# First token group of phase A: rebalancing layer-norm tile statistics and the first router copy between ScalarE and VectorE, and dropping the PE filler matmuls

A Trainium2 kernel in raw Bass, reviewed for correctness before it was run.

## The reference

~~~python
import numpy as np
import jax
import jax.numpy as jnp
def _softmax(x, axis=-1):
    return jax.nn.softmax(x, axis=axis)
def _gelu(x):
    return jax.nn.gelu(x, approximate=True)
def _silu(x):
    return jax.nn.silu(x)
def _sigmoid(x):
    return jax.nn.sigmoid(x)
def _layernorm(x, axis=-1, eps=1e-05):
    m = jnp.mean(x, axis=axis, keepdims=True)
    v = jnp.var(x, axis=axis, keepdims=True)
    return (x - m) / jnp.sqrt(v + eps)
def _scatter_add(tgt, idx, src, axis=0):
    return tgt.at[idx].add(src)
def _segment_sum(src, seg, n):
    return jax.ops.segment_sum(src, seg, n)
kernel_name = 'mk_prb_d1_jaxref_r2_013e1a'
def setup_inputs(seed: int=0):
    np.random.seed(seed)
    _w = jnp.asarray
    def _L0_attn_setup():
        import jax, jax.numpy as jnp
        import numpy as np
        H = 2048
        D = H // 4
        key = jax.random.key(seed)
        k1, k2, k3, k4, k5 = jax.random.split(key, 5)
        x = jax.random.normal(k1, (4, 2048, H), dtype=jnp.float32)
        s_in = 1.0 / np.sqrt(H)
        Wqkv = jax.random.normal(k2, (H, 3 * D), dtype=jnp.float32) * s_in
        bqkv = jax.random.normal(k3, (3 * D,), dtype=jnp.float32) * 0.01
        Wo = jax.random.normal(k4, (D, H), dtype=jnp.float32) * (1.0 / np.sqrt(D))
        bo = jax.random.normal(k5, (H,), dtype=jnp.float32) * 0.01
        return {'x': x, 'Wqkv': Wqkv, 'bqkv': bqkv, 'Wo': Wo, 'bo': bo}
    _L0_attn_in = _L0_attn_setup()
    def _L0_ffn_setup():
        import jax, jax.numpy as jnp
        import numpy as np
        IN_F = 2048
        OUT_F = 2048
        RANK = 8
        NUM_EXPERTS = 64
        TOP_K = 16
        ROUTER_DIM = 16
        ALPHA = 32
        SCALING = ALPHA / TOP_K
        BOTTLENECK = NUM_EXPERTS * RANK
        key = jax.random.key(seed)
        ks = jax.random.split(key, 5)
        x = jax.random.normal(ks[0], (4, 2048, IN_F), dtype=jnp.float32)
        bound_a = float(np.sqrt(6.0 / IN_F))
        A_w = jax.random.uniform(ks[1], (BOTTLENECK, IN_F), jnp.float32, -bound_a, bound_a)
        B_w = jax.random.normal(ks[2], (OUT_F, BOTTLENECK), dtype=jnp.float32) * 0.02
        Wq_w = jax.random.normal(ks[3], (ROUTER_DIM, IN_F), dtype=jnp.float32) * 0.02
        keys = jax.random.normal(ks[4], (NUM_EXPERTS, ROUTER_DIM), dtype=jnp.float32) * 0.01
        return {'x': x, 'A_w': A_w, 'B_w': B_w, 'Wq_w': Wq_w, 'keys': keys}
    _L0_ffn_in = _L0_ffn_setup()
    _d = {'L0_attn_x': _L0_attn_in['x'], 'L0_attn_Wqkv': _L0_attn_in['Wqkv'], 'L0_attn_bqkv': _L0_attn_in['bqkv'], 'L0_attn_Wo': _L0_attn_in['Wo'], 'L0_attn_bo': _L0_attn_in['bo'], 'L0_ffn_A_w': _L0_ffn_in['A_w'], 'L0_ffn_B_w': _L0_ffn_in['B_w'], 'L0_ffn_Wq_w': _L0_ffn_in['Wq_w'], 'L0_ffn_keys': _L0_ffn_in['keys']}
    _x0 = _d['L0_attn_x']
    _d['L0_attn_x'] = jax.random.normal(jax.random.fold_in(jax.random.key(seed), 1), (2, 2048, 2048), dtype=_x0.dtype)
    del _x0
    return _d
def reference(L0_attn_x, L0_attn_Wqkv, L0_attn_bqkv, L0_attn_Wo, L0_attn_bo, L0_ffn_A_w, L0_ffn_B_w, L0_ffn_Wq_w, L0_ffn_keys):
    def _L0_attn_ref(x, Wqkv, bqkv, Wo, bo):
        import jax, jax.numpy as jnp
        import numpy as np
        H = 2048
        D = H // 4
        B, S, C = x.shape
        d = C // 4
        qkv = jnp.einsum('bsc,cf->bsf', x, Wqkv) + bqkv
        qkv = qkv.reshape(B, S, 3, d)
        q, k, v = (qkv[:, :, 0], qkv[:, :, 1], qkv[:, :, 2])
        scale = 1.0 / jnp.sqrt(jnp.float32(d)).astype(x.dtype)
        attn = jnp.einsum('bqd,bkd->bqk', q, k) * scale
        attn = jax.nn.softmax(attn, axis=-1)
        out = jnp.einsum('bqk,bkd->bqd', attn, v)
        return jnp.einsum('bqd,dc->bqc', out, Wo) + bo
    def _L0_ffn_ref(x, A_w, B_w, Wq_w, keys):
        import jax, jax.numpy as jnp
        import numpy as np
        IN_F = 2048
        OUT_F = 2048
        RANK = 8
        NUM_EXPERTS = 64
        TOP_K = 16
        ROUTER_DIM = 16
        ALPHA = 32
        SCALING = ALPHA / TOP_K
        BOTTLENECK = NUM_EXPERTS * RANK
        q = jnp.einsum('bsd,rd->bsr', x, Wq_w)
        scores = jnp.einsum('bsr,er->bse', q, keys)
        top_vals, top_idx = jax.lax.top_k(scores, TOP_K)
        top_w = jax.nn.softmax(top_vals, axis=-1)
        gate = jnp.sum(jax.nn.one_hot(top_idx, NUM_EXPERTS, dtype=top_w.dtype) * top_w[..., None], axis=-2)
        z = jnp.einsum('bsd,nd->bsn', x, A_w)
        z = z.reshape(*z.shape[:-1], NUM_EXPERTS, RANK)
        z_gated = (z * gate[..., None]).reshape(*z.shape[:-2], BOTTLENECK)
        out = jnp.einsum('bsn,on->bso', z_gated, B_w) * SCALING
        return out
    x = L0_attn_x
    xn = _layernorm(x, axis=-1)
    x = x + _L0_attn_ref(xn, L0_attn_Wqkv, L0_attn_bqkv, L0_attn_Wo, L0_attn_bo) + _L0_ffn_ref(xn, L0_ffn_A_w, L0_ffn_B_w, L0_ffn_Wq_w, L0_ffn_keys)
    return x
_drawn_inputs = setup_inputs
def setup_inputs(seed=0):
    import zlib
    import numpy as np
    out = dict(_drawn_inputs(seed))
    spreads = {}
    factors = {'L0_attn_bqkv': 5.802, 'L0_attn_bo': 5.737}
    for name, (base, spread) in spreads.items():
        noise = np.random.default_rng([zlib.crc32(name.encode()), seed]).standard_normal(out[name].shape)
        drawn = base * np.exp(spread * noise) if base else spread * noise
        out[name] = jnp.asarray(drawn.astype(out[name].dtype))
    for name, factor in factors.items():
        out[name] = (out[name] * factor).astype(out[name].dtype)
    return out
~~~

## The kernel before

This version passed the check below.

Parts that the change does not touch are left out, as marked.

~~~python
from contextlib import ExitStack
import concourse.bass as bass
from concourse import mybir
ALU = mybir.AluOpType
ACT = mybir.ActivationFunctionType
F32 = mybir.dt.float32
F32R = mybir.dt.float32r
AX = mybir.AxisListType
P = 128
BANKS = 8
W = 512
LOWEST = -3.0e38
def static(v):
    return isinstance(v, int)
def wait(engine, sem, value):
    if static(value) and value <= 0:
        return
    engine.wait_ge(sem, value)
class Chain:
    def __init__(self, engine, sem, base):
        self.engine, self.sem, self.base, self.n = engine, sem, base, 0
    def step(self, instruction):
# ... lines 23 to 29 left out
def layer_kernel(nc, x, xT, W_blocks, b_cols, Wo, bo, B_T, WqT, keysT, out):
    T, C = x.shape
    D = Wo.shape[0]
    NE, RD = keysT.shape[1], keysT.shape[0]
    RANK = D // NE
    NB = 2
    S = T // NB
    KT = C // P
    TG = 1024
    NG = T // TG
    QG = 512
    NQ = T // QG
    KEYT = S // P
    DT = D // P
    assert D == W and KT == 16 and KEYT == 16 and DT == 4 and NG == 4
    k_scr = nc.dram_tensor("k_scratch", [D, T], F32, kind="Internal").ap()
    q_scr = nc.dram_tensor("q_scratch", [D, T], F32, kind="Internal").ap()
    z_scr = nc.dram_tensor("z_scratch", [T, D], F32, kind="Internal").ap()
    v_scr = nc.dram_tensor("v_scratch", [T, D], F32, kind="Internal").ap()
    stat_scr = nc.dram_tensor("stat_scratch", [NG, 2, TG], F32, kind="Internal").ap()
    split_scr = nc.dram_tensor("split_scratch", [60, 2, P, 2 * W], F32, kind="Internal").ap()
    t_scr = nc.dram_tensor("t_scratch", [4, 2, C // 2, W], F32, kind="Internal").ap()
    with ExitStack() as whole:
        def sb(name, shape, dt=F32):
            return whole.enter_context(nc.sbuf_tensor(name, shape, dt))
        psum = whole.enter_context(nc.psum_tensor("psum", [P, BANKS, W], F32))
        common = {
            "ident": sb("ident", [P, P]),
            "ones": sb("ones", [P, P]),
            "b_col": sb("b_col", [P, 3 * D // P]),
        }
        ahead = Programs()
        with ExitStack() as a_memory:
            first = phase_a(nc, a_memory, whole, psum, common, x, xT, W_blocks, b_cols, WqT, keysT, Wo, B_T,
                            k_scr, q_scr, z_scr, v_scr, split_scr, stat_scr, t_scr, ahead, T, C, D, NE, RD, RANK, KT, TG, NG)
        second = phase_b(nc, whole, psum, common, first, ahead, x, Wo, bo, B_T, k_scr, q_scr, z_scr, v_scr, split_scr, out,
                         T, C, D, S, QG, NQ, KEYT, DT)
# ... lines 67 to 89 left out
ORDER = [("x11", "b11"), ("x12", "b21"), ("x12", "b22"), ("x21", "t3"), ("x22", "t4"), ("x22", "t2"), ("x11", "t1")]
CHAINED = (1, 4, 6)
SPLIT_TILES = 32
AHEAD_AT = [(5, 1), (5, 3), (5, 5), (5, 7), (6, 1)]
def out_home(w, i):
    return SPLIT_TILES + w * 14 + i
X12_AT = (3, 3)
T_FROM = {3: 2, 5: 3, 6: 5}
SUMMED = {2: "t3", 3: "t2", 4: "t4", 5: "t1"}
BIAS = [[4, 5, 0, 1], [6, 7, 2, 3]]
STATS_AT = [(1, 1), (1, 2), (1, 5), (2, 1), (2, 2), (2, 3), (2, 5), (2, 6)]
STATS0_AT = [(1, 1), (1, 2), (1, 5), (1, 6), (1, 7), (2, 1), (2, 2), (2, 3)]
NORM_AT = [(4, 1), (4, 2), (4, 3), (4, 5), (5, 1), (5, 2), (5, 3), (5, 5), (6, 1), (6, 2), (6, 3), (6, 6)]
NORM = [(b, p) for b in (1, 2, 0, 3) for p in range(4)]
NORM0 = [(0, 0), (0, 1), (0, 2), (0, 3), (1, 0), (1, 1), (1, 2), (1, 3),
         (2, 0), (3, 0), (2, 1), (3, 1), (2, 2), (3, 2), (2, 3), (3, 3)]
NORM1_AT = [(4, 3), (4, 4), (4, 5), (4, 6), (5, 2), (5, 5), (5, 7), (6, 1), (6, 2), (6, 3), (6, 4), (6, 5)]
NORM1 = [(1, 0), (1, 1), (1, 2), (1, 3), (2, 0), (2, 1), (2, 2), (0, 0), (0, 1), (0, 2), (0, 3), (2, 3),
         (3, 0), (3, 1), (3, 2), (3, 3)]
MIX0_AT = [(0, 6), (0, 7), (1, 0), (1, 1), (1, 2), (1, 3), (1, 4), (1, 5), (1, 6)]
MIX0 = [((2, 0),), ((3, 0), "s3"), ("s4", (2, 1)), ((3, 1), "s3"), ("s4", (2, 2)), ((3, 2), "s3"), ("s4", (2, 3)),
        ((3, 3), "s3"), ("s4",)]
OWN_AT = {(0, 0): 4, (0, 1): 5, (0, 2): 6, (0, 3): 7}
OWN = [2, 4, 5, 6, 7]
OWN0 = [0, 1, 3]
X_BLOCK = {"x11": 0, "x12": 1, "x21": 2, "x22": 3}
W_INPUT = {"b11": 0, "b12": 1, "b21": 2, "b22": 3}
W_SUM = {"t1": 0, "t3": 1, "t4": 2, "t2": 3}
C11, C21, C22, C12 = range(4)
PIECES = ("b21", "b22", "b11", "b12")
OUT_PARTS = [("b21", 2), ("b22", 5), ("b11", 0), ("t3", 1), ("t2", 4), ("t4", 3), ("t1", 6)]
OUT_PIECE = {"b21": "b21", "b22": "b22", "b11": "b11", "t3": "b12", "t2": "b11", "t4": "b21", "t1": "b22"}
OUT_SUMS = {3: ("b22", "b12"), 4: ("b12", "b11"), 5: ("b21", "b11"), 6: ("b22", "b11")}
def phase_a(nc, memory, whole, psum, common, x, xT, W_blocks, b_cols, WqT, keysT, Wo, B_T,
            k_scr, q_scr, z_scr, v_scr, split_scr, stat_scr, t_scr, ahead, T, C, D, NE, RD, RANK, KT, TG, NG):
    NTOK = TG // P
    HT = NTOK // 2
    HK = KT // 2
    NI = len(ORDER)
    PART = HK // 2
    IPI = 2 * PART
    IPG = NI * IPI
    SPG = NI * PART
    RAW = 2
    M_R = 72
    EPS = 1e-5
    HALF_W = D // 2
    HE = NE // 2
    EVA, EVD = 16, 48
    TILE_STEPS = 5
    RSTD_STEPS = 4
    GATE_STEPS = 4 * HT + 6
    STAT_STEPS = 5
    def sb(name, shape, dt=F32):
        return memory.enter_context(nc.sbuf_tensor(name, shape, dt))
    def sem(name):
        return whole.enter_context(nc.semaphore(name))
    ident, ones, b_col = (common[n] for n in ("ident", "ones", "b_col"))
    xb = sb("xb", [P, 4, HK, W])
    mean_rstd = sb("mean_rstd", [P, 2, TG])
# ... lines 150 to 155 left out
    part = sb("part", [P, 3, 2 * HT, W])
    score = sb("score", [P, NTOK, NE])
    left = sb("left", [P, HT, NE])
    rq = sb("rq", [2 * RD, 2, W])
    wq = sb("wq", [P, KT, M_R], F32R)
    wq_raw = sb("wq_raw", [P, KT, RD])
    keys2 = sb("keys2", [2 * RD, NE])
    stats = sb("stats", [P, 4, 6])
    total = sb("total", [P, NTOK])
    less_mean = sb("less_mean", [P, NTOK])
    squares = sb("squares", [P, NTOK])
    mv_square = sb("mv", [P, 32])
    mv = mv_square[:, 0:2 * NTOK].rearrange("p (a j) -> p a j", a=2)
    mv_turned = sb("mv_turned", [P, 32])
    var = sb("var", [P, NTOK])
    std = sb("std", [P, NTOK])
    rs0 = sb("rs0", [P, NTOK])
    rs1 = sb("rs1", [P, NTOK])
    rs2 = sb("rs2", [P, NTOK])
# ... lines 175 to 241 left out
    NPARTS = len(OUT_PARTS)
    UNITS = 2 * (D // P)
# ... lines 244 to 263 left out
    def t_block(name, s):
        return t_scr[W_SUM[name], s // PART, s % PART * 2 * P:(s % PART + 1) * 2 * P, :].rearrange(
            "(a p) w -> p a w", p=P)
    def first_rows(j):
        source = (rows[:, 0, :], part[:, 0, 0:4, :].rearrange("p a c -> p (a c)"),
                  part[:, 0, 4:8, :].rearrange("p a c -> p (a c)"), xb[:, 3, 0:4, :].rearrange("p a c -> p (a c)"))
        return source[j]
    def own_rows(j):
        source = (rows[:, 1, :], part[:, 1, 0:4, :].rearrange("p a c -> p (a c)"),
                  part[:, 1, 4:8, :].rearrange("p a c -> p (a c)"), part[:, 2, 0:4, :].rearrange("p a c -> p (a c)"))
# ... lines 274 to 287 left out
    EV_D = {(2, 0): 0, (2, 1): 4, (3, 0): 8, (3, 1): 12, (4, 0): 16, (4, 1): 20, (5, 0): 24, (5, 1): 28,
            (6, 0): 32, (6, 1): 40}
    EV_A = {(0, 0): 0, (0, 1): 4, (1, 0): 8, (1, 1): 12}
# ... lines 291 to 308 left out
    HOME = {C11: 1, C21: 0, C22: 1, C12: 2}
# ... lines 310 to 314 left out
    def sync(sp):
        def load_w(g, idx, s):
            n = item(g, idx, s)
            if static(g) and g == 0:
# ... lines 319 to 325 left out
                if idx == 4:
                    source = w_block("b21", s // PART, s % PART)
                    sp.dma_start(w_raw[:, s % RAW], source).then_inc(s_raw[s % RAW], 16)
                    return
            else:
# ... lines 331 to 357 left out
        def constants():
            sp.dma_start(wq_raw[:].rearrange("p k r -> p (k r)"), WqT).then_inc(s_const, 16)
            sp.dma_start(keys2[0:RD, :], keysT).then_inc(s_const, 16)
            sp.dma_start(keys2[RD:2 * RD, :], keysT).then_inc(s_const, 16)
            sp.dma_start(b_col[:], b_cols).then_inc(s_const, 16)
        constants()
        sp.wait_ge(s_row0[1], 16)
        load_w(0, 0, 0)
        sp.wait_ge(s_row0[2], 16)
        load_w(0, 0, 1)
        def body(g, more):
# ... lines 369 to 436 left out
    def scalar(act):
# ... lines 438 to 489 left out
        def own_load(j):
            act.dma_start(own_rows(j), x[j * P:(j + 1) * P, :]).then_inc(s_row0[j - HT], 16)
        def rows_load(g, j):
            act.dma_start(rows[:, j % 2, :], x[bass.ds(g * TG + j * P, P), :]).then_inc(s_rows[j % 2], 16)
        def moments(g, j):
            col = slice(j, j + 1)
            if static(g) and g == 0:
                tile = first_rows(j) if j < HT else own_rows(j)
                chain = Chain(act, s_moments, OWN.index(j) * STAT_STEPS)
                act.wait_ge(s_row0[j % HT], 16 * (j // HT + 1))
            else:
                tile = rows[:, j % 2, :]
# ... lines 502 to 512 left out
        def store_stats(g):
            act.wait_ge(s_turned, g + 1)
            for q in range(4):
                act.dma_start(stat_scr[bass.ds(g, 1)].rearrange("o a (j q r) -> q (o a j) r", q=4, r=32)[q],
                              mv_turned[32 * q:32 * q + 2 * NTOK, :]).then_inc(s_mst, 16)
        def broadcast_stats(g):
            act.wait_ge(s_mst, 64 * (g + 1))
            for a in range(2):
                act.dma_start(mean_rstd[:, a, :], stat_scr[bass.ds(g, 1), a, :].to_broadcast([P, NTOK * P])
                              ).then_inc(s_mld, 16)
        def broadcast_own():
# ... lines 524 to 526 left out
        for j in range(HT):
            act.dma_start(first_rows(j), x[j * P:(j + 1) * P, :]).then_inc(s_row0[j], 16)
        for p in range(PART):
            x_load(0, 0, p)
        act.wait_ge(s_ones, 1)
        nc.scalar.activation(std[:, 0:1], ones[:, 0:1], ACT.Sqrt).then_inc(s_std, 1)
        act.wait_ge(s_const, 64)
        act.wait_ge(s_wq, 1)
        nc.scalar.activation(wq[:, :, 0:RD], wq_raw[:], ACT.Copy).then_inc(s_wq, 1)
        act.wait_ge(s_tiles, 1)
        own_load(HT)
        moments(0, OWN[0])
        square_roots(1, slice(0, HT))
        act.wait_ge(s_tiles, 2)
        own_load(HT + 1)
        for a in range(2):
            act.wait_ge(s_spread, a + 1)
            nc.scalar.activation(mean_rstd[:, a, 0:W], psum[:, 6 + a, :], ACT.Copy).then_inc(s_stat0, 1)
            if a == 0:
                split_weights(0, 0, 0)
                own_load(HT + OWN[0])
                act.wait_ge(s_tiles, 3)
                own_load(HT + 3)
# ... lines 550 to 553 left out
        def body(g, more):
            first = static(g) and g == 0
            for idx in range(NI):
                for s in range(IPI):
                    if s + 1 < IPI:
                        split_weights(g, idx, s + 1)
                    elif idx + 1 < NI:
                        split_weights(g, idx + 1, 0)
                    elif more:
                        split_weights(g + 1, 0, 0)
                    if first and idx == 0:
                        if s < 3:
                            split_x(0, 0, s + 1)
                    elif s == 0:
                        split_x(g, idx, PART - 1)
                    if s > PART and idx + 1 < NI:
                        split_x(g, idx + 1, s - PART - 1)
                    elif s > PART and more:
                        split_x(g + 1, 0, s - PART - 1)
                    if first and (idx, s) in OWN_AT:
                        moments(0, OWN_AT[idx, s])
                    if idx == 0 and s == PART - 1 and not first:
                        act.wait_ge(s_rq, g * 4 + 1)
                        nc.scalar.activation(rq[:, 0, :], psum[0:2 * RD, 4, :], ACT.Copy).then_inc(s_rqA, 1)
                    if idx == 0 and s == PART:
                        take_p1_kq(g)
                    if idx == 1 and s == 0:
                        take_p1_zv(g)
                    if idx == 1 and s == PART:
                        take_c11_kq(g)
                    if idx == 2 and s == 0:
                        take_c11_zv(g)
                    if idx in (2, 5) and s == 2:
                        h = idx // 5
                        act.wait_ge(s_score, 2 * g + h + 1)
                        wait(act, s_gated, g * 4 * HT)
                        nc.scalar.activation(score[:, h * HT:(h + 1) * HT, :].rearrange("p j e -> p (j e)"),
                                             psum[:, 5, 0:HT * NE], ACT.Copy).then_inc(s_sc, 1)
                    if not more and idx == NI - 1:
                        ahead.scalar(act, s)
                    if not more:
                        out_high(idx * IPI + s)
                    if idx in (2, 5) and s == IPI - 1:
# ... lines 597 to 600 left out
                    if first and idx == 0:
                        if s == 4:
                            square_roots(2, slice(HT, NTOK))
                        if s == 5:
                            store_stats(0)
                        if s == 6:
                            broadcast_own()
                    if more:
# ... lines 609 to 612 left out
                        if (idx, s) in stats_at:
                            j = stats_at.index((idx, s))
                            moments(g + 1, j)
                            if j + 2 < NTOK:
                                rows_load(g + 1, j + 2)
                        if (idx, s) == ((2, 5) if first else (3, 2)):
                            square_roots(g + 3, slice(0, NTOK))
                        if (idx, s) == ((2, 7) if first else (3, 4)):
                            store_stats(g + 1)
                        if (idx, s) == ((3, 1) if first else (3, 7)):
                            act.wait_ge(s_xn[3], (g + 1) * PART)
                            broadcast_stats(g + 1)
                        if (idx, s) == (3, 7) and not first:
                            wait(act, s_slo, pair(g, 2, PART - 1) + 1)
                            for p in range(PART):
# ... lines 628 to 648 left out
    def tensor(pe):
        def router(g, which, i, bank, block_k):
# ... lines 651 to 655 left out
            if i == PART - 1:
                mm.then_inc(s_rq, 1)
        def scores(g, h):
            if h == 0:
# ... lines 660 to 667 left out
        def bank_free(g, idx, side, b):
# ... lines 669 to 676 left out
            if side == 1 and b == 0 and idx == 0:
                pe.wait_ge(s_rqA, g + 1)
            if side == 1 and b == 0 and idx == 3:
                pe.wait_ge(s_rqD, 3 * g + 2)
# ... lines 681 to 686 left out
        ROUTED = {(0, 0): (0, 4, 0), (1, 1): (1, 0, HK), (3, 0): (2, 4, 0), (4, 1): (3, 0, HK)}
        def body(g, more):
            for idx in range(NI):
                for s in range(IPI):
# ... lines 691 to 700 left out
                    for a in range(2):
# ... lines 702 to 704 left out
                        for b in range(HT):
# ... lines 706 to 710 left out
                            if side == 0:
                                cols = slice(b * P, (b + 1) * P)
                                parts = ((wh[:, cols], xh), (wh[:, cols], xl), (wl[:, cols], xh))
                            else:
                                toks = slice(b * P, (b + 1) * P)
                                parts = ((xh[:, toks], wh), (xh[:, toks], wl), (xl[:, toks], wh))
                            for n, (stationary, moving) in enumerate(parts):
                                mm = pe.matmul(psum[:, bank, :], stationary, moving,
                                               start=(k == 0 and n == 0 and not chained),
                                               stop=(k == HK - 1 and n == 2), skip_group_check=True)
                            if k == HK - 1 and b < HT - 1:
                                mm.then_inc((s_kq, s_zv)[side], 1)
                        if routed and a == (1 if halved else 0):
                            which, bank, block_k = ROUTED[idx, side]
                            if i == 0:
                                if bank == 0:
                                    bank_read(pe, g, idx, 0, 0)
                                elif idx == 0:
                                    bank_read(pe, g - 1, NI - 1, 1, 0)
                                    if static(g) and g == 0:
                                        pe.wait_ge(s_wq, 3)
                                else:
                                    bank_read(pe, g, idx - 1, 1, 0)
                            router(g, which, i, bank, block_k)
                    mm.then_inc(s_used, 1)
                    if (idx, s) in ((2, 1), (5, 1)):
                        scores(g, idx // 5)
        def idle_matmuls(n):
            for _ in range(n):
                pe.matmul(psum[:, 5, 0:P], ones[:], ones[:], start=True, stop=True)
        pe.wait_ge(s_ones, 2)
        for a in range(2):
            for j in range(HT):
                if a == 0 and j == 2:
                    idle_matmuls(9)
                pe.wait_ge(s_diag, HT + 1 if a else j + 1)
                mm = pe.matmul(psum[:, 6 + a, j * P:(j + 1) * P], ones[:], stat_diag[a][:, j, :],
                               start=True, stop=True)
            mm.then_inc(s_spread, 1)
            idle_matmuls((3, 6)[a])
        loop(pe, body)
    def gate_z(dve, g, c):
        nh = 1 if c in (C22, C12) else 0
        bank_read(dve, g, {C11: 1, C21: 5, C22: NI - 1, C12: NI - 1}[c], 1, HT - 1)
        dve.wait_ge(s_gate, (2 * g + half_of(c) + 1) * GATE_STEPS)
        for j in range(HT):
            tile = part[:, HOME[c], HT + j, 0:HALF_W].rearrange("p (e r) -> p e r", r=RANK)
            gate = score[:, half_of(c) * HT + j, nh * HE:(nh + 1) * HE].unsqueeze(2).to_broadcast([P, HE, RANK])
            nc.vector.tensor_tensor(tile, tile, gate, ALU.mult).then_inc(s_gated, 1)
    def take_last_side(dve, g, side):
        for b in range(HT):
            bank_done(dve, g, NI - 1, side, b)
            for home in (1, 2):
                nc.vector.tensor_tensor(part[:, home, HT * side + b, :], psum[:, HT * side + b, :],
                                        part[:, home, HT * side + b, :], ALU.add).then_inc(s_evD, 1)
    def vector(dve):
        def split_weights(g, idx, s):
            n = item(g, idx, s)
# ... lines 769 to 794 left out
        def out_sum(n):
            u, k = n // NPARTS, n % NPARTS
            if k not in OUT_SUMS:
                return
            name, other = OUT_SUMS[k]
# ... lines 800 to 838 left out
            if block == 0:
                dve.wait_ge(s_x[block][p], 16 * (g + 1))
            elif block == 1 and static(g) and g == 0:
                dve.wait_ge(s_x12, 16)
            elif block == 1:
                dve.wait_ge(s_x[block][p], 16 * g)
            elif static(g) and g == 0:
                dve.wait_ge((s_tload1, s_tload)[block - 2][p], 16)
            else:
                dve.wait_ge(s_x[block][p], 16 * g)
            nc.vector.tensor_tensor(x_pair(block, p), x_pair(block, p), stat_of(0, half), ALU.subtract
                                    ).then_inc(s_xsub, 1)
        def normalise_end(g, block, p, count):
            dve.wait_ge(s_xsub, count)
            nc.vector.tensor_tensor(x_pair(block, p), x_pair(block, p), stat_of(1, block // 2), ALU.mult
                                    ).then_inc(s_xn[block], 1)
        def stats_of_tile(j, n):
            chain = Chain(dve, s_stat, n * TILE_STEPS)
            dve.wait_ge(s_row0[j], 16)
            source = first_rows(j)
            for c in range(4):
                chain.step(nc.vector.bn_stats(stats[:, c, :], source[:, c * W:(c + 1) * W]))
            chain.wait()
            dve.sem_inc(s_tiles, 1)
            chain.link(nc.vector.bn_aggr(mv[:, :, j], stats[:].rearrange("p a b -> p (a b)")))
            nc.vector.tensor_copy(var[:, j:j + 1], mv[:, 1, j:j + 1]).then_inc(s_mv, 1)
            if j < 2:
                mean_diagonal(j)
        def mean_diagonal(j):
            if j == 0:
                dve.wait_ge(s_ones, 2)
            nc.vector.tensor_scalar(stat_diag[0][:, j, :], ident[:], mv[:, 0, j:j + 1], None,
                                    ALU.mult).then_inc(s_diag, 1)
        def rstd_ready(count, cols):
            dve.wait_ge(s_amv, count)
            rstd_start(cols)
        def rstd_start(cols):
            nc.vector.tensor_scalar(var[:, cols], var[:, cols], EPS, None, ALU.add).then_inc(s_var, 1)
        def rstd_finish(event, base, cols):
            chain = Chain(dve, s_stat, base)
            dve.wait_ge(s_std, event + 1)
# ... lines 880 to 888 left out
        def pick_experts(g, h):
            tiles = slice(h * HT, (h + 1) * HT)
            chain = Chain(dve, s_gate, (2 * g + h) * GATE_STEPS)
            dve.wait_ge(s_sc, 2 * g + h + 1)
# ... lines 893 to 911 left out
        def finish_gates(g, h):
            tiles = slice(h * HT, (h + 1) * HT)
            chain = Chain(dve, s_gate, (2 * g + h) * GATE_STEPS + 4 * HT + 1)
            dve.wait_ge(s_gexp, 2 * g + h + 1)
# ... lines 916 to 948 left out
        def take_router(g, which):
            dve.wait_ge(s_rq, 4 * g + which + 1)
            if which == 1:
                dve.wait_ge(s_rqA, g + 1)
                nc.vector.tensor_tensor(rq[:, 1, :], psum[0:2 * RD, 0, :], rq[:, 0, :], ALU.add).then_inc(s_rqD, 1)
            elif which == 2:
                nc.vector.tensor_tensor(rq[:, 0, :], rq[:, 0, :], psum[0:2 * RD, 4, :], ALU.subtract
                                        ).then_inc(s_rqD, 1)
            else:
                dve.wait_ge(s_rqD, 3 * g + 2)
                nc.vector.tensor_tensor(rq[:, 0, :], rq[:, 0, :], psum[0:2 * RD, 0, :], ALU.add).then_inc(s_rqD, 1)
        nc.vector.memset(ones[:], 1.0)
        nc.vector.memset(mv_square[:, 2 * NTOK:], 0.0)
        nc.vector.memset(ident[:], 0.0).then_inc(s_ones, 1)
        nc.vector.memset(wq[:].bitcast(F32), 0.0).then_inc(s_wq, 1)
        for n, j in enumerate(OWN0):
            stats_of_tile(j, n)
        dve.wait_ge(s_mv, HT - 1)
        dve.wait_ge(s_amv, 1)
        rstd_start(slice(0, HT))
# ... lines 969 to 1004 left out
        def body(g, more):
            first = static(g) and g == 0
            for idx in range(NI):
                for s in range(IPI):
                    if s == 0:
                        if idx == 0 and not first:
                            for b in range(2):
                                bank_done(dve, g - 1, NI - 1, 1, b)
# ... lines 1013 to 1029 left out
                    if s == 0:
                        if not (first and idx == 0):
                            split_x(g, idx, PART - 1)
                        if idx >= 3:
                            take_side(g, idx - 1, 1, (2, 3))
                    if s == 1 and idx == 0 and not first:
                        for b in range(2, HT):
                            bank_done(dve, g - 1, NI - 1, 1, b)
                            for home in (1, 2):
                                nc.vector.tensor_tensor(part[:, home, HT + b, :], psum[:, HT + b, :],
                                                        part[:, home, HT + b, :], ALU.add).then_inc(s_evD, 1)
                    if s == PART and 2 <= idx < NI - 1:
                        take_side(g, idx, 0, (2, 3))
                    if first and s % PART == 0:
                        sums_due(idx, s)
                    if s == PART and idx == NI - 1:
                        take_last_side(dve, g, 0)
                    if s > PART and idx + 1 < NI:
                        split_x(g, idx + 1, s - PART - 1)
                    elif s > PART and more:
                        split_x(g + 1, 0, s - PART - 1)
                    if first and idx == 0:
                        if s < 3:
                            split_x(0, 0, s + 1)
                        if s == 3:
                            norm_pair(0, 1, 0)
                            dve.wait_ge(s_rq, 1)
                            nc.vector.tensor_copy(rq[:, 0, :], psum[0:2 * RD, 4, :]).then_inc(s_rqA, 1)
                        if 4 <= s <= 6:
                            norm_pair(0, 1, s - 3)
                        if s == 4:
                            rstd_ready(len(OWN), slice(HT, NTOK))
                            rstd_finish(2, (HT - 1) * TILE_STEPS + RSTD_STEPS, slice(HT, NTOK))
                            turn_stats(0)
                    if first and (idx, s) in MIX0_AT:
                        step = MIX0_AT.index((idx, s))
                        for unit in MIX0[step]:
                            if unit in ("s3", "s4"):
                                mix(0, unit, step // 2 if unit == "s3" else step // 2 - 1)
                            else:
                                norm_pair(0, *unit)
                    if idx == 0 and 2 <= s <= 5 and not first:
                        norm_pair(g, 3, s - 2)
                    if not first and idx == 1 and 1 <= s <= PART:
                        s3(g, s - 1)
                        s4(g, s - 1)
                    if idx == 4 and 1 <= s <= PART:
                        s2(g, s - 1)
                    if idx == 5 and 1 <= s <= PART:
                        s1(g, s - 1)
                    if idx == 0 and s == 6 and not first:
                        gate_z(dve, g - 1, C22)
                    if idx == 0 and s == 7 and not first:
                        gate_z(dve, g - 1, C12)
                    if idx == 1 and s == IPI - 1:
# ... lines 1085 to 1087 left out
                    if idx == 4 and s == IPI - 1:
                        take_router(g, 3)
                    if not more and idx == NI - 1:
                        ahead.vector(dve, s)
                    if not more:
                        n = idx * IPI + s
                        out_low(n)
                        if n + 1 < UNITS * NPARTS:
                            out_sum(n + 1)
                    if idx in (2, 5) and s == 6:
                        pick_experts(g, idx // 5)
                    if idx == 3 and s == 2:
                        finish_gates(g, 0)
                        gate_z(dve, g, C11)
                    if idx == 6 and s == 6:
                        finish_gates(g, 1)
                        gate_z(dve, g, C21)
                    if more:
                        if (idx, s) == ((2, 5) if first else (3, 2)):
                            rstd_ready(NTOK * g + NTOK + len(OWN), slice(0, NTOK))
                        if (idx, s) == ((2, 6) if first else (3, 3)):
                            rstd_finish(g + 3, (HT - 1) * TILE_STEPS + RSTD_STEPS * (g + 2), slice(0, NTOK))
                            turn_stats(g + 1)
                        if first and (idx, s) in NORM1_AT:
                            block, p = NORM1[NORM1_AT.index((idx, s))]
                            norm_pair(1, block, p)
                        elif not first and (idx, s) in NORM_AT:
                            block, p = NORM[NORM_AT.index((idx, s))]
                            norm_pair(g + 1, block, p)
        assert len(STATS_AT) == NTOK
        loop(dve, body)
    def gpsimd(pool):
        pool.wait_ge(s_ones, 1)
        nc.gpsimd.affine_select(out=ident[:], in_=ident[:], compare_op=ALU.not_equal, fill=1.0, base=0,
                                pattern=[[-1, P]], channel_multiplier=1).then_inc(s_ones, 1)
        def load_summand(idx, s, source):
            pool.dma_start(t_tile(idx, s), source).then_inc(s_tload[s % PART], 16)
        def tile_free(idx, s):
            pool.wait_ge(s_tstore[s % PART], 16 * t_uses(idx, s))
            pool.wait_ge(s_tsum, t_number(idx, s))
# ... lines 1128 to 1135 left out
        def load_b11(s):
            if s == 0:
                pool.wait_ge(s_amv, len(OWN) + NTOK)
            if s < PART:
                pool.wait_ge(s_tsum, t_number(2, PART + s))
# ... lines 1141 to 1166 left out
        def load_piece(u, name):
            kt, col = u % (D // P), (int(name[2]) - 1) * (C // 2) + u // (D // P) * W
            source = (Wo if name[1] == "1" else B_T)[kt * P:(kt + 1) * P, col:col + W]
            pool.dma_start(out_piece(u, name), source).then_inc(s_uload if name == "b21" else s_uload1, 16)
        def store_part(n):
            u, product = n // NPARTS, OUT_PARTS[n % NPARTS][1]
# ... lines 1173 to 1175 left out
            pool.dma_start(split_scr[tile, :, :, kt % 2 * W:(kt % 2 + 1) * W].rearrange("h p c -> p h c"),
                           out_split(n).bitcast(F32)).then_inc(s_ust[n % 2], 16)
        pool.wait_ge(s_amv, len(OWN) + NTOK * (NG - 1))
        for name in ("b21", "b22", "b11", "b12"):
            load_piece(0, name)
# ... lines 1181 to 1218 left out
def phase_b(nc, whole, psum, common, first, ahead, x, Wo, bo, B_T, k_scr, q_scr, z_scr, v_scr, split_scr, out,
            T, C, D, S, QG, NQ, KEYT, DT):
    RING = 4
    HN = C // 2
    QT = QG // P
    PR = 4
    IPI = 8
    MISC_S, MISC_V = 7, 2
    SCALE = float(D) ** -0.5
    BATCH = S // QG
    LEN = {"S": KEYT // 2, "V": KEYT // 2, "O": 14}
    PRODUCTS = [("x11", "b11"), ("s3", "t3"), ("x12", "b21"), ("x22", "t4"), ("s2", "t2"), ("s4", "b22"), ("s1", "t1")]
    CHAINED = (2, 3, 6)
    NP = len(PRODUCTS)
    BANK_A, BANK_B = [4, 5, 2, 3], [6, 0, 1, 7]
    def bank_set(w, q):
        return (BANK_A, BANK_B)[(q + (w == NQ - 1)) % 2]
    V_BANKS = {0: [3, 4, 5, 6], 1: [0, 1, 7, 3]}
    Z_BANKS = {1: [4, 6, 5]}
# ... lines 1238 to 1246 left out
    OUT_ORDER = (C22, C21, C12, C11)
    EV = {0: 0, 1: 12, 2: 16, 3: 20, 4: 24, 5: 28, 6: 32}
    EVS = 40
    X_SUMS = {"x11": 0, "x12": 0, "x22": 0, "s1": 1, "s2": 2, "s3": 1, "s4": 3}
    MAX_STEPS = KEYT - 1
    assert NQ == 2 * BATCH and BATCH == 4 and KEYT == 16 and DT == 4
    STAGES = [("S", 0), ("S", 1), ("V", 0), ("V", 1)]
# ... lines 1254 to 1256 left out
    ITEMS = [(kind, t, i) for kind, t in STAGES for i in range(LEN[kind])]
    NUMBER = {item: n for n, item in enumerate(ITEMS)}
# ... lines 1259 to 1263 left out
    SPLITS = [n for n in range(len(ITEMS)) if is_split(n)]
# ... lines 1265 to 1278 left out
    def sb(name, shape, dt=F32):
        return whole.enter_context(nc.sbuf_tensor(name, shape, dt))
    def alias(name, shape, dt=F32):
        with nc.sbuf_tensor(name, shape, dt) as view:
            return view
    def sem(name):
        return whole.enter_context(nc.semaphore(name))
# ... lines 1286 to 1417 left out
    KEPT = {"next": 0}
    def sync(sp, early=None, step=0):
# ... lines 1420 to 1424 left out
        def keep_before(n):
            while KEPT["next"] < 2 * LEN["S"] and SPLITS[KEPT["next"]] < n:
                keep(SPLITS[KEPT["next"]])
                KEPT["next"] += 1
        def source(n):
            kind, t, i = ITEMS[n]
            base = t // BATCH * S
# ... lines 1432 to 1544 left out
    def scalar(act, step=None):
# ... lines 1546 to 1632 left out
        def high_x(w, j):
# ... lines 1634 to 1639 left out
            else:
# ... lines 1641 to 1645 left out
                if w == 2 and j < 2:
                    act.wait_ge(b_lo, SPLITS.index(number("S", BATCH, LEN["S"] - 1)) + 1)
            nc.scalar.activation(hi, source, ACT.Copy).then_inc(b_xhi, 1)
        def scores(t):
            for i in range(LEN["S"]):
# ... lines 1651 to 1742 left out
    def tensor(pe):
# ... lines 1744 to 1803 left out
        def total(t):
# ... lines 1805 to 1811 left out
            pe.matmul(psum[:, MISC_V, :], ones[:].bitcast(F32R), sum_hi[:], start=True, stop=False)
            pe.matmul(psum[:, MISC_V, :], ones[:].bitcast(F32R), sum_lo[:], start=False, stop=True).then_inc(b_sum, 1)
        def transpose_z(t, m):
            if m < 3:
# ... lines 1816 to 2006 left out
    def vector(dve, step=None):
# ... lines 2008 to 2106 left out
        def low_x(w, j):
# ... lines 2108 to 2110 left out
            source = x_sum(w, j) if X_SUMS[name] else x_block(w, name, j % 2)
            nc.vector.tensor_tensor(lo, source, hi.bitcast(F32), ALU.subtract).then_inc(b_xlo, 1)
        def add_bias(w, c):
            dve.wait_ge(b_x[c], 16 * (w + 2))
# ... lines 2115 to 2271 left out
def kernel(L0_attn_x, L0_attn_Wqkv, L0_attn_bqkv, L0_attn_Wo, L0_attn_bo, L0_ffn_A_w, L0_ffn_B_w,
# ... lines 2273 to 2276 left out
    B, S, C = L0_attn_x.shape
    D = L0_attn_Wo.shape[0]
# ... lines 2279 to 2300 left out
    args = [nc.dram_tensor(name, a.shape, mybir.dt.from_np(a.dtype), kind="ExternalInput").ap()
            for name, a in arrays.items()]
    out = nc.dram_tensor("out", [B * S, C], F32, kind="ExternalOutput").ap()
# ... lines 2304 to 2307 left out
~~~

## The change

The change shortens ScalarE's work at the start of the first token group. Row statistics for tiles 5 and 7 move to VectorE's `bn_stats`/`bn_aggr` path at steps 2 and 3 of the first product, so ScalarE keeps only tiles 2, 4 and 6. In exchange ScalarE takes the first router evacuation, as it already does in later groups. The filler matmuls that occupied PE while the statistics were spread are removed, and the semaphore bases that follow are shifted for the two extra tiles.

~~~diff
--- before.py
+++ after.py
@@ -108,10 +108,10 @@
          (3, 0), (3, 1), (3, 2), (3, 3)]
 MIX0_AT = [(0, 6), (0, 7), (1, 0), (1, 1), (1, 2), (1, 3), (1, 4), (1, 5), (1, 6)]
 MIX0 = [((2, 0),), ((3, 0), "s3"), ("s4", (2, 1)), ((3, 1), "s3"), ("s4", (2, 2)), ((3, 2), "s3"), ("s4", (2, 3)),
         ((3, 3), "s3"), ("s4",)]
-OWN_AT = {(0, 0): 4, (0, 1): 5, (0, 2): 6, (0, 3): 7}
-OWN = [2, 4, 5, 6, 7]
+OWN_AT = {(0, 0): 4, (0, 2): 6}
+OWN = [2, 4, 6]
 OWN0 = [0, 1, 3]
 X_BLOCK = {"x11": 0, "x12": 1, "x21": 2, "x22": 3}
 W_INPUT = {"b11": 0, "b12": 1, "b21": 2, "b22": 3}
 W_SUM = {"t1": 0, "t3": 1, "t4": 2, "t2": 3}
@@ -571,9 +571,9 @@
                     elif s > PART and more:
                         split_x(g + 1, 0, s - PART - 1)
                     if first and (idx, s) in OWN_AT:
                         moments(0, OWN_AT[idx, s])
-                    if idx == 0 and s == PART - 1 and not first:
+                    if idx == 0 and s == PART - 1:
                         act.wait_ge(s_rq, g * 4 + 1)
                         nc.scalar.activation(rq[:, 0, :], psum[0:2 * RD, 4, :], ACT.Copy).then_inc(s_rqA, 1)
                     if idx == 0 and s == PART:
                         take_p1_kq(g)
@@ -734,21 +734,15 @@
                             router(g, which, i, bank, block_k)
                     mm.then_inc(s_used, 1)
                     if (idx, s) in ((2, 1), (5, 1)):
                         scores(g, idx // 5)
-        def idle_matmuls(n):
-            for _ in range(n):
-                pe.matmul(psum[:, 5, 0:P], ones[:], ones[:], start=True, stop=True)
         pe.wait_ge(s_ones, 2)
         for a in range(2):
             for j in range(HT):
-                if a == 0 and j == 2:
-                    idle_matmuls(9)
                 pe.wait_ge(s_diag, HT + 1 if a else j + 1)
                 mm = pe.matmul(psum[:, 6 + a, j * P:(j + 1) * P], ones[:], stat_diag[a][:, j, :],
                                start=True, stop=True)
             mm.then_inc(s_spread, 1)
-            idle_matmuls((3, 6)[a])
         loop(pe, body)
     def gate_z(dve, g, c):
         nh = 1 if c in (C22, C12) else 0
         bank_read(dve, g, {C11: 1, C21: 5, C22: NI - 1, C12: NI - 1}[c], 1, HT - 1)
@@ -853,10 +847,10 @@
             nc.vector.tensor_tensor(x_pair(block, p), x_pair(block, p), stat_of(1, block // 2), ALU.mult
                                     ).then_inc(s_xn[block], 1)
         def stats_of_tile(j, n):
             chain = Chain(dve, s_stat, n * TILE_STEPS)
-            dve.wait_ge(s_row0[j], 16)
-            source = first_rows(j)
+            dve.wait_ge(s_row0[j % HT], 16 * (j // HT + 1))
+            source = first_rows(j) if j < HT else own_rows(j)
             for c in range(4):
                 chain.step(nc.vector.bn_stats(stats[:, c, :], source[:, c * W:(c + 1) * W]))
             chain.wait()
             dve.sem_inc(s_tiles, 1)
@@ -1050,17 +1044,18 @@
                         split_x(g + 1, 0, s - PART - 1)
                     if first and idx == 0:
                         if s < 3:
                             split_x(0, 0, s + 1)
+                        if s in (2, 3):
+                            stats_of_tile(HT + 2 * s - 3, s + 1)
                         if s == 3:
                             norm_pair(0, 1, 0)
-                            dve.wait_ge(s_rq, 1)
-                            nc.vector.tensor_copy(rq[:, 0, :], psum[0:2 * RD, 4, :]).then_inc(s_rqA, 1)
                         if 4 <= s <= 6:
                             norm_pair(0, 1, s - 3)
                         if s == 4:
+                            dve.wait_ge(s_mv, HT + 1)
                             rstd_ready(len(OWN), slice(HT, NTOK))
-                            rstd_finish(2, (HT - 1) * TILE_STEPS + RSTD_STEPS, slice(HT, NTOK))
+                            rstd_finish(2, (HT + 1) * TILE_STEPS + RSTD_STEPS, slice(HT, NTOK))
                             turn_stats(0)
                     if first and (idx, s) in MIX0_AT:
                         step = MIX0_AT.index((idx, s))
                         for unit in MIX0[step]:
@@ -1105,9 +1100,9 @@
                     if more:
                         if (idx, s) == ((2, 5) if first else (3, 2)):
                             rstd_ready(NTOK * g + NTOK + len(OWN), slice(0, NTOK))
                         if (idx, s) == ((2, 6) if first else (3, 3)):
-                            rstd_finish(g + 3, (HT - 1) * TILE_STEPS + RSTD_STEPS * (g + 2), slice(0, NTOK))
+                            rstd_finish(g + 3, (HT + 1) * TILE_STEPS + RSTD_STEPS * (g + 2), slice(0, NTOK))
                             turn_stats(g + 1)
                         if first and (idx, s) in NORM1_AT:
                             block, p = NORM1[NORM1_AT.index((idx, s))]
                             norm_pair(1, block, p)
~~~

## The check

The check is the build for the chip, then a run in the instruction-level simulator with its race detector on. The run must end, and the outputs must be finite and agree with the reference within bounds. The ways it can end:

A. it passes
B. a data race: two accesses to the same memory (SBUF, PSUM or DRAM) that nothing orders, a PSUM bank conflict among them
C. a semaphore race: a wait that different increments can meet, or an increment or clear that is not ordered with a wait and can change what the wait sees
D. deadlock or hang: instructions wait on each other for ever, whether the build finds the cycle, the simulator stops, or the run times out
E. NaN or inf turns up in an output or on the way
F. wrong values: finite, but they differ from the reference by more than the check allows
G. a read of memory that was never written or still holds another tile's data, or an access out of bounds
H. the build refuses the kernel: no space, an operand or instruction that the hardware rules do not allow, or a check of the builder such as low-precision accumulation
I. the chip stops the program with an error

## The review, before the run

**Tile assignment.** `HT + 2 * s - 3` with HT = 4 gives tile 5 at s = 2 and tile 7 at s = 3. With `OWN0 = [0, 1, 3]` and `OWN = [2, 4, 6]`, every tile is covered exactly once.

**Loads.** The wait `16 * (j // HT + 1)` asks for 32 on `s_row0[1]` and `s_row0[3]`. The second increment of each comes from `own_load(HT + 1)` and `own_load(HT + 3)`, both issued by ScalarE before its body. This is safe and cannot deadlock.

**`s_tiles`, `s_mv`, `s_amv`.**
- `s_tiles` now reaches 5. The visible waits ask for 1, 2 and 3, all on the earlier tiles.
- `s_mv` gets 3 + 2 = 5 increments, matching `dve.wait_ge(s_mv, HT + 1)`.
- `s_amv` waits follow `len(OWN)` = 3. ScalarE does tile 2 in the prologue, 4 at s = 0 and 6 at s = 2, so `rstd_ready(len(OWN), ...)` at s = 4 is satisfiable.
- `OWN.index(j)` keeps the `s_moments` bases dense.

**Router copy.** ScalarE at s = 3 waits for `s_rq` at 1, which PE raises in its own step 3. The ScalarE splits that PE needs for that step were issued at s ≤ 2. `s_rqA` still gets one increment per group, and the PE and VectorE waits on `g + 1` hold. VectorE no longer reads bank 4 here, so no new bank conflict appears.

**Idle matmuls.** They wrote only bank 5 and signalled nothing. The visible consumer of bank 5 is the score copy, fed by `scores`.

**Reuse of the row buffers.** Tile 5 sits in `part[:, 1, 0:4]`, and the accumulator homes suggest ScalarE next writes it with C11 at (1, 4). ScalarE has by then passed `square_roots(2, ...)`, which should depend on VectorE's `rstd_start` after tile 7. Tile 7's `part[:, 2, 0:4]` is apparently next written by VectorE itself.

**`s_stat`, the place that deserves the least trust.** Each `stats_of_tile` adds TILE_STEPS = 5 increments and each `rstd_finish` adds RSTD_STEPS = 4.
- The prologue tiles n = 0, 1, 2 bring the count to 15.
- The first-half `rstd_finish` must run in the prologue. PE waits on `s_diag` at `HT + 1` and ScalarE waits on `s_spread` at 2 before either enters its body.
- The old second base, `(HT - 1) * TILE_STEPS + RSTD_STEPS` = 19, confirms that the first call consumed 15 to 19.

Tile 5 is called as `stats_of_tile(5, 3)`, and `Chain(dve, s_stat, n * TILE_STEPS)` gives base 15. The semaphore already stands at 19, so the base omits RSTD_STEPS. The four `bn_stats` raise it from 19 to 23, but `chain.wait()` asks for 15 + 4 = 19, which holds before any of them finishes.

`bn_aggr` therefore reads `stats` with nothing ordering it after the `bn_stats` writes. The wait after `link` asks for 20, so one finished `bn_stats` satisfies it. The `tensor_copy` into `var` then reads `mv[:, 1, 5]` without waiting for `bn_aggr`, whose increment is 24.

Tile 7 repeats this with base 20 where 24 is true. Its `bn_stats` may also overwrite `stats` while tile 5's `bn_aggr` still reads it.

Sharing an engine does not close the hazard. The Trainium skill's VectorE page states that the drain between operations does not make a same-engine read-after-write safe, and that a stale read was measured without a semaphore. The kernel's own chains and `s_xsub` waits assume the same rule.

The later bases are right: `(HT + 1) * TILE_STEPS + RSTD_STEPS` = 29, then 33 for the next group. Only the two new tile chains lack the four. Low bases mean waits that pass too early, so no hang follows. A simulator that executes in order might even compute correct numbers, but its race detector should report `stats` first.

**Numerics and shapes.** `own_rows` has the same flattened row shape as `first_rows`, and `bn_stats` over four 512-wide chunks is unchanged.

Chances: A 6%, B 83%, C 3%, D 2%, E 1%, F 3%, G 1%, H 1%, I 0%.

Forecast: B

## The result

The version failed with a data race.

~~~text
RaceCondition: Single-core race (core 0)
READ(stats) without proper synchronization with prior op WRITE(stats) which is DVE instruction #55, but this READ is only synchronized with DVE instructions through #52.
Prior Instruction I-19132 : DVE BNStats wait:S[s_row0_1]>=32 out=[dt.float32@stats_set:[[24, 128], [1, 6]]] in=[dt.float32@part_set+4096:[[12288, 128], [1, 512]]]  update:S[s_stat]++1
Current Instruction I-19138 : DVE BNStatsAggregate out=[dt.float32@mv_set+5:[[32, 128], [8, 2]]] in=[dt.float32@stats_set:[[24, 128], [1, 24]]]  update:S[s_stat]++1
~~~

## The repair

A later version passed the same check. Against the failing version:

~~~diff
--- before.py
+++ after.py
@@ -841,19 +841,19 @@
             else:
                 dve.wait_ge(s_x[block][p], 16 * g)
             nc.vector.tensor_tensor(x_pair(block, p), x_pair(block, p), stat_of(0, half), ALU.subtract
                                     ).then_inc(s_xsub, 1)
         def normalise_end(g, block, p, count):
             dve.wait_ge(s_xsub, count)
             nc.vector.tensor_tensor(x_pair(block, p), x_pair(block, p), stat_of(1, block // 2), ALU.mult
                                     ).then_inc(s_xn[block], 1)
         def stats_of_tile(j, n):
-            chain = Chain(dve, s_stat, n * TILE_STEPS)
+            chain = Chain(dve, s_stat, n * TILE_STEPS + (RSTD_STEPS if j > HT else 0))
             dve.wait_ge(s_row0[j % HT], 16 * (j // HT + 1))
             source = first_rows(j) if j < HT else own_rows(j)
             for c in range(4):
                 chain.step(nc.vector.bn_stats(stats[:, c, :], source[:, c * W:(c + 1) * W]))
             chain.wait()
             dve.sem_inc(s_tiles, 1)
             chain.link(nc.vector.bn_aggr(mv[:, :, j], stats[:].rearrange("p a b -> p (a b)")))
             nc.vector.tensor_copy(var[:, j:j + 1], mv[:, 1, j:j + 1]).then_inc(s_mv, 1)
             if j < 2:
~~~

## Why

The fault is a wrong semaphore base for the two statistics tiles that the change moves to VectorE. The new call is `stats_of_tile(HT + 2 * s - 3, s + 1)`, and the function begins with `chain = Chain(dve, s_stat, n * TILE_STEPS)`.

With HT = 4, the step s = 2 calls `stats_of_tile(5, 3)`, so the base is 15. That formula assumes only earlier statistics tiles have raised `s_stat`. Three tiles from `OWN0 = [0, 1, 3]` do bring it to 15, but the first-half `rstd_finish` then adds RSTD_STEPS = 4 more.

The old base of the second `rstd_finish`, `(HT - 1) * TILE_STEPS + RSTD_STEPS`, is 19 and says the same. So the count stands at 19 when tile 5 starts.

The four `bn_stats` raise it from 19 to 23. After them, `chain.wait()` asks for base plus four steps, which is 19. The last increment of `rstd_finish` has already met that value. The wait says nothing about the four writes of `stats`, and `bn_aggr` may read them at once.

The message fits. The prior instruction waits for `S[s_row0_1]>=32` and reads `part_set+4096`, which is the start of `part[:, 1, ...]`, the home of tile 5. It writes six values at the start of `stats_set`, so it is the first of the four chunks.

The current instruction writes `mv_set+5`, column 5 of `mv`, and reads all 24 values of `stats`. The tool says the read is synchronized only through DVE instruction #52, while that first write is #55.

By the same arithmetic, tile 7 has base 20 where 24 is true. The wait after `link` in tile 5 asks for 20, which one finished `bn_stats` satisfies, so the `tensor_copy` into `var` is unordered with `bn_aggr` too. The run stopped at the first report, so neither of these was shown.

The repair is one line: `chain = Chain(dve, s_stat, n * TILE_STEPS + (RSTD_STEPS if j > HT else 0))`. The test `j > HT` is true for tiles 5 and 7 and false for 0, 1 and 3.

Tile 5 now has base 19 and waits for 23 before `bn_aggr`. Tile 7 has base 24 and ends at 29. That equals the next base already in the failing version, `(HT + 1) * TILE_STEPS + RSTD_STEPS`. This is a cure: each wait now needs the increments of the instructions whose results are read.

No other line differs in the repair shown, and the repaired version passed. The router copy on ScalarE, the removed filler matmuls, the new `OWN` lists and the row waits therefore did not need changing.

The evidence leaves some points open. The bodies of `Chain` and `rstd_finish` are not printed in full, so their counts rest on the constants and the bases. What makes #52 the last ordered instruction is not shown. Nor is it known whether the failing version's values would have been right.

## On a chip

It could do harm on a chip: `bn_aggr` might read the last chunk of `stats` stale, and the copy into `var` might read `mv` stale. The Trainium skill's VectorE page says the drain does not make a same-engine read-after-write safe and reports stale reads between consecutive operations without a semaphore. It also reports that one intervening VectorE operation removed the effect, so the first chunk named by the tool is the less likely victim; this pair of instructions was not measured there, and nothing was run on a chip.

## The review in hindsight

The forecast of B was right, and so was the cause. The deciding step was to count `s_stat` through the prologue with numbers: 15 after three tiles, 19 after the first `rstd_finish`, against a base of 15 for `stats_of_tile(5, 3)`. The review took the missing four from the old second base, `(HT - 1) * TILE_STEPS + RSTD_STEPS`, although the `rstd_finish` call in the prologue was not printed.

It also named the buffer the tool would report, `stats`, and gave the corrected bases, 19 and 24, that the repair produces.

It refused to treat one engine's program order as a guarantee, which was needed to choose B over a pass. Its further claims, about the `tensor_copy` into `var` and about tile 7 overwriting `stats`, rest on the same low bases but were not shown by the run; the second also depends on waits between the two tiles that are not all printed.

## What to carry to other kernels

When a helper computes its semaphore base from a call index, list every other producer that raises the same semaphore between the old call sites and the new one. A base that is too low does not by itself make its wait hang: earlier increments can meet the wait, and the reads behind it may then be unordered. Check that each chain's base equals the count left by the previous chain; here the next base, 29, was right while the two chains before it were four short. Being on one engine is no excuse for skipping this, since the Trainium skill's VectorE page records stale same-engine reads.
